# A change to a kernel

A Trainium2 kernel in raw Bass. Each change is traced through the code before it is run; then its result is given, and at the end why.

## The inputs

From the reference program:

~~~python
kernel_name = 'mk_dlrm_tower_d1_rec_r8_b570c2'
~~~

The reference program's inputs, by name, type and shape:

~~~text
dense_ctx: float32 [1024, 16]
ids: int32 [1024, 40]
tbl_0: float32 [125000, 16]
tbl_1: float32 [125000, 16]
tbl_2: float32 [1000, 16]
tbl_3: float32 [125000, 16]
tbl_4: float32 [1250, 16]
tbl_5: float32 [125000, 16]
tbl_6: float32 [125000, 16]
tbl_7: float32 [12500, 16]
tbl_8: float32 [1000, 16]
tbl_9: float32 [12500, 16]
tbl_10: float32 [12500, 16]
tbl_11: float32 [1000, 16]
tbl_12: float32 [125000, 16]
tbl_13: float32 [12500, 16]
tbl_14: float32 [125000, 16]
tbl_15: float32 [125000, 16]
tbl_16: float32 [125000, 16]
tbl_17: float32 [1250, 16]
tbl_18: float32 [1250, 16]
tbl_19: float32 [1000, 16]
tbl_20: float32 [125000, 16]
tbl_21: float32 [1250, 16]
tbl_22: float32 [1000, 16]
tbl_23: float32 [1250, 16]
tbl_24: float32 [1250, 16]
tbl_25: float32 [125000, 16]
tbl_26: float32 [12500, 16]
tbl_27: float32 [12500, 16]
tbl_28: float32 [1250, 16]
tbl_29: float32 [125000, 16]
tbl_30: float32 [125000, 16]
tbl_31: float32 [125000, 16]
tbl_32: float32 [1000, 16]
tbl_33: float32 [1250, 16]
tbl_34: float32 [12500, 16]
tbl_35: float32 [1000, 16]
tbl_36: float32 [1000, 16]
tbl_37: float32 [1000, 16]
tbl_38: float32 [1000, 16]
tbl_39: float32 [1000, 16]
W_top1: float32 [400, 512]
b_top1: float32 [512]
W_top2: float32 [512, 256]
b_top2: float32 [256]
W_top3: float32 [256, 1]
L0_rec_k0: float32 [128, 40, 40]
L0_rec_k1: float32 [128, 128, 40]
L0_rec_k2: float32 [128, 128, 40]
~~~

## The kernel

This version passes the check below. Parts that the changes do not touch are left out, as marked.

~~~python
from contextlib import ExitStack
import concourse.bass as bass
from concourse import mybir
F32 = mybir.dt.float32
F32R = mybir.dt.float32r
I32 = mybir.dt.int32
ALU = mybir.AluOpType
ACT = mybir.ActivationFunctionType
AX = mybir.AxisListType
P = 128
M, D = 40, 16
BATCH = 1024
QC = 512
QB = QC // D
QUADS = BATCH // QB
BB = P // D
JB = QC // P
BLOCKS = QUADS * JB
TB = P // BB
PARTIES = [*((first, 2 * TB) for first in range(0, BLOCKS - 2 * TB, 2 * TB)),
           (BLOCKS - 2 * TB, TB), (BLOCKS - TB, TB)]
ENDS = [first + size for first, size in PARTIES]
PARTY = max(size for first, size in PARTIES)
PARTY_OF_BLOCK = [i for i, (first, size) in enumerate(PARTIES) for k in range(size)]
MC = QC // P
CHUNKS = M // MC
M1 = M + 1
UNITS = [(0, 0, QC // 2), (0, QC // 2, QC // 2), *((n, 0, QC) for n in range(1, QUADS))]
UNIT_OF_BLOCK = [v for v, (n, at, cols) in enumerate(UNITS) for j in range(cols // P)]
UNIT_OF_QUAD = [1, *range(2, QUADS + 1)]
PACK = P // QB
EACH = M // PACK
HALF_PACK, HALF_EACH = 2 * PACK, EACH // 2
TURNS = 3
GP = TURNS * M
GROUPS = (M // 2 + 1) // TURNS
FIRST = GROUPS
ROWS = M + M // 2
HALF_ROWS = M + M // 2 + M // 10
PAIRS = ((0, 2), (2, 4), (4, 6), (6, 7))
HALF_PARTS = (0, 2, 4, 7)
NA = [5] * BLOCKS
NA[2:10:2] = [4] * 4
NA[BLOCKS - 2:] = [6, 7]
ND = [CHUNKS - n for n in NA]
YA, YD = 2, 3
RING = 8
A_LIST = [(b, a) for b in range(BLOCKS) for a in range(NA[b])]
V_LIST = [(b, c) for b in range(BLOCKS) for c in range(ND[b])]
A_AT = {chunk: i for i, chunk in enumerate(A_LIST)}
V_AT = {chunk: i for i, chunk in enumerate(V_LIST)}
SUMS_BEFORE = [sum(max(n - 1, 0) for n in NA[:b]) for b in range(BLOCKS + 1)]
AHEAD = [CHUNKS - n for n in ND]
# ... lines 54 to 56 left out
LATE_SUMS = 5
def slots():
    out, at = [], 0
    for b in range(BLOCKS):
        ahead = A_LIST[at:at + AHEAD[b]]
        at += len(ahead)
        size = max(ND[b] + len(ahead), CHUNKS)
        row, v = [], 0
        for u in range(size):
            if v < -(-(u + 1) * ND[b] // size):
                row.append(("V", b, v))
                v += 1
            elif ahead:
                row.append(("A", *ahead.pop(0)))
            else:
                row.append(None)
        assert v == ND[b] and not ahead
        out.append(row)
    assert at == len(A_LIST)
    return out
SLOTS = slots()
_times = [b + a / NA[b] for b, a in A_LIST] + [BLOCKS]
GATHERS_AT = [min((QUADS - 2) * EACH, 3 + int(_t * EACH / JB) + min(int(_t / 2), EACH - 3)) for _t in _times]
FRONT = {"first": (-24,), "pair": (-20, -13, -6, 2), "layer1": (1, 3, 5, 7, 8, 10, 11), "scalars": (17,),
         "ec": (17,), "x1_high": (12,), "x1_low": (13,), "z1": (14,)}
FRONT_OF_2 = {"first": (1,), "pair": (3, 6, 9, 11), "layer1": (9, 11, 13, 15, 17, 19, 20), "scalars": (4,),
              "ec": (5,), "x1_high": (21,), "x1_low": (22,), "z1": (23,)}
FRONT_OF_3 = {"first": (-8,), "pair": (-6, -2, 2, 6), "layer1": (1, 3, 5, 7, 8, 10, 11), "scalars": (-3,),
              "ec": (-3,), "x1_high": (12,), "x1_low": (13,), "z1": (14,)}
FRONT_OF_4 = {**FRONT, "first": (-17,), "pair": (-15, -11, -6, 2)}
FRONT_OF_HALF = {"first": ((0, 5),), "pair": ((0, 6), (0, 7), (0, 8), (0, 9)),
                 "layer1": ((0, 9), (0, 10), (0, 10), (0, 11), (0, 11), (1, 0), (1, 0)), "scalars": ((0, 8),),
                 "ec": ((0, 9),), "x1_high": ((1, 1),), "x1_low": ((1, 2),), "z1": ((1, 3),)}
FRONT_OF_1 = {"first": ((1, 8),), "pair": ((1, 9), (2, 0), (2, 1), (2, 3)),
              "layer1": ((2, 2), (2, 3), (2, 4), (2, 6), (2, 7), (2, 9), (2, 9)), "scalars": ((2, 0),),
              "ec": ((2, 1),), "x1_high": ((2, 10),), "x1_low": ((3, 0),), "z1": ((3, 2),)}
FRONTS = {2: FRONT_OF_2, 3: FRONT_OF_3, 4: FRONT_OF_4}
GB = 2
GRAMS = BLOCKS // GB
HALF = P // 2
HB = BB // 2
TURNED_AT = GB * HB * M1
MERGE_AT, MERGE_LATE_AT = 1, 4
GRAM_PLACES = [(GB * n + 3, 7) for n in range(GRAMS - 1)]
GRAM_PLACES[0:2] = (4, 6), (6, 9)
GRAM_AT = {at: n for n, at in enumerate(GRAM_PLACES)}
L3_FROM, L3_PARTS = 29, 14
Z_AFTER = L3_FROM + L3_PARTS
def chunks_after(b, u):
    ended = sum(end <= b for end in ENDS[:-1])
    return ended - 1, (b - ENDS[ended - 1] + 1) * CHUNKS + u if ended else -1
def place(name, i, v):
    if v <= 2:
        return (FRONT_OF_HALF, FRONT_OF_1)[v - 1][name][i]
    n = v - 1
    return divmod((n - 1) * JB * CHUNKS + FRONTS.get(n, FRONT)[name][i], CHUNKS)
STEPS_AT = {}
for _name in FRONT:
    for _v in range(1, len(UNITS)):
        for _i in range(len(FRONT[_name])):
            STEPS_AT.setdefault(place(_name, _i, _v), []).append((_name, _i, _v))
def grams_before(at):
    return sum(gram < at for gram in GRAM_PLACES)
def front_steps(b, u):
    return STEPS_AT.get((b, u), ())
def cin_tower(nc, e_rows, e_half, dense_t, ids, base, table, w1, b1, w2, b2, w3, k0_first, k0_second, k1_t, k2_t, out):
    B = BATCH
    H1, H2 = w1.shape[1], w2.shape[1]
    F1, F2 = H1 // P, H2 // P
    DC = dense_t.shape[0]
    with ExitStack() as ctx:
        def sb(name, shape, dt=F32):
            return ctx.enter_context(nc.sbuf_tensor(name, shape, dt))
        def shared(name, shape):
            with nc.sbuf_tensor(name, shape, F32) as tensor:
                pass
            return tensor, sb(name + "_late", shape, F32R)
        def sem(name):
            return ctx.enter_context(nc.semaphore(name))
# ... lines 136 to 139 left out
        rotated_odd, rotated_late = shared("rotated1", [P, GROUPS + 1, QC])
        rotated = [rotated_even, rotated_odd]
        k0s = sb("k0s", [GP, GROUPS, P])
        x1h = [sb(f"x1h{i}", [P, QC], F32R) for i in range(2)]
        x1l = [sb(f"x1l{i}", [P, QC], F32R) for i in range(2)]
        ec = [sb(f"ec{i}", [P, JB, M]) for i in range(4)]
# ... lines 146 to 153 left out
        sums = partial[:, :, MC:2 * MC, :].rearrange("p a k o -> p a (k o)")
        x2 = [sb(f"x2{i}", [P, P]) for i in range(2 * GB)]
        mask = sb("mask", [P, BB])
        ebd = [sb(f"ebd{i}", [P, JB, BB, M1]) for i in range(2)]
        G = sb("G", [P, M1, PARTY * BB])
        k1_raw = G[:].rearrange("p m b -> p (m b)")[:, 0:M * P]
        ident = sb("ident", [P, P])
        z = [sb(f"z{i}", [P, B]) for i in range(3)]
        late = rotated[0][:].rearrange("p g c -> p (g c)")
        w1z = late[:, 0:3 * H1].rearrange("p (k n) -> p k n", k=3)
        w2s = late[:, 3 * H1:3 * H1 + F1 * H2].rearrange("p (k n) -> p k n", k=F1)
# ... lines 165 to 170 left out
        def mlp_operands(k1_part):
            sizes = (3 * H1, F1 * H2, F2, H1, B)
            ends = [sum(sizes[:n + 1]) for n in range(len(sizes))]
            rows = (P, P, P, DC, DC)
            return [k1_part[0:p, end - size:end] for p, size, end in zip(rows, sizes, ends)]
        operands = [w1z_flat, w2_flat, w3s[:], w1d, dense]
        operands_hi, operands_lo = mlp_operands(k1h), mlp_operands(k1l)
        def pieces(buffer):
            return [buffer[:, first:first + QC] for first in range(0, buffer.shape[1], QC)]
        free = [*pieces(rotated_late[:].rearrange("p g c -> p (g c)")), x1h[0][:], x1h[1][:], x1l[0][:], x1l[1][:],
                *pieces(scaled_late[:].rearrange("p r c -> p (r c)")), *pieces(k2_late[:])]
        z_hi, z_lo = ([free[6 * half + 3 * part:6 * half + 3 * part + 3] for half in range(2)] for part in range(2))
        h_hi, h_lo = ([free[12 + 6 * part:12 + 6 * part + F1], free[12 + 6 * part + F1:12 + 6 * part + F1 + F2]]
                      for part in range(2))
        G_flat = G[:].rearrange("p m b -> p (m b)")
        relu = [G_flat[:, (F1 + F2 + n) * QC:(F1 + F2 + n + 1) * QC] for n in range(3)]
        hidden = (F1, F2, 1)
        JOBS = [(half, layer, f) for half, layer in ((0, 0), (0, 1), (1, 0), (0, 2), (1, 1), (1, 2))
                for f in range(hidden[layer])]
        PARTS = [job for job in JOBS if job[1] < 2]
        y = partial[0:1, 0, :, :].rearrange("p k o -> p (k o)")
        def bank(name):
            return ctx.enter_context(nc.psum_tensor(name, [P, QC], F32))
        y_act = [bank(f"y_act{i}") for i in range(YA)]
        y_dve = [bank(f"y_dve{i}") for i in range(YD)]
        x1_ps, g_ps, f_ps = bank("x1_ps"), bank("g_ps"), bank("f_ps")
        k1_banks = [*y_act, *y_dve]
        mlp_banks = [*y_act, *y_dve, x1_ps, f_ps]
        ids_in, k0_in, k2_in, late_in = sem("ids_in"), sem("k0_in"), sem("k2_in"), sem("late_in")
        ids_first_in = sem("ids_first_in")
        k1_in = [sem(f"k1_in{part}") for part in range(CHUNKS // 2)]
        gathered = [sem(f"gathered{i}") for i in range(4)]
        stored = [sem(f"stored{i}") for i in range(3)]
        first_in = [sem(f"first_in{i}") for i in range(3)]
        groups_in = [sem(f"groups_in{i}") for i in range(2)]
        half_in = [sem(f"half_in{i}") for i in range(len(HALF_PARTS) - 1)]
        placed = [sem(f"placed{i}") for i in range(2)]
        out_done = sem("out_done")
        pool_const, ids_ready, sum_step = sem("pool_const"), sem("ids_ready"), sem("sum_step")
        scalars_turned, l1_step, ya_ready, yd_ready = (
            sem("scalars_turned"), sem("l1_step"), sem("ya_ready"), sem("yd_ready"))
        g_done, z3_done, mlp_done = sem("g_done"), sem("z3_done"), sem("mlp_done")
        k1h_ready, k1_copied, first_copied, ec_ready, x1h_ready = (
            sem("k1h_ready"), sem("k1_copied"), sem("first_copied"), sem("ec_ready"), sem("x1h_ready"))
        scaled_ready, g_out, z_out, mlp_out, split_high = (
            sem("scaled_ready"), sem("g_out"), sem("z_out"), sem("mlp_out"), sem("split_high"))
        k0_ready, k1l_ready, ebd_cleared, pair_ready = (
            sem("k0_ready"), sem("k1l_ready"), sem("ebd_cleared"), sem("pair_ready"))
        x1l_ready, z1_out, acc_step, x2_ready = sem("x1l_ready"), sem("z1_out"), sem("acc_step"), sem("x2_ready")
        split_low, h_high, h_low = sem("split_low"), sem("h_high"), sem("h_low")
        STORES, LOADS = 2, TURNS
        def lane(v, lanes):
            return lanes if v == 0 else UNITS[v][0] % lanes
        def gathered_count(v):
            n = UNITS[v][0]
            if v == 0:
                return 16 * HALF_EACH
            return 16 * (HALF_EACH if n % 3 == 0 else EACH) + 16 * EACH * (n // 3)
        def stored_count(v):
            return 16 * STORES * (1 if v == 0 else UNITS[v][0] // 2 + 1)
        def loaded_count(v):
            return 16 * LOADS * (1 if v == 0 else UNITS[v][0] // 2 + 1)
        def placed_count(n):
            return 16 * BB * (n // 2 + 1)
        def sums_count(b):
            return SUMS_BEFORE[b + 1]
        def used_count(i):
            b, a = A_LIST[i]
            return SUMS_BEFORE[b] + max(a, 1)
        def seeded_count(b):
            return MC * (V_AT[b, 0] + 1)
        def block_count(b):
            return MC * (V_AT[b, ND[b] - 1] + 1)
        LATE = 7 * 16
        K1_PARTS = CHUNKS // 2
        def e_rows_of(v):
            n, at, cols = UNITS[v]
            if v < 2:
                return e_half[v * HALF_ROWS:(v + 1) * HALF_ROWS, :]
            return e_rows[n * ROWS:(n + 1) * ROWS, :]
        def load_rows(engine, v, first_group, end_group, landed):
            n, at, cols = UNITS[v]
            for a in range(TURNS):
                dst = rotated[n % 2][a * M:(a + 1) * M, first_group:end_group, at:at + cols]
                rows = e_rows_of(v)
                row = 0 if first_group == FIRST else TURNS * first_group + a
                rows = rows[row:row + M, :]
                (down, _), (across, _) = rows.ap
                src = bass.AP(tensor=rows.tensor, offset=rows.offset,
                              ap=[[down, M], [TURNS * down, end_group - first_group], [across, cols]])
                engine.dma_start(dst, src).then_inc(landed, 16)
        block = ctx.enter_context(nc.Block())
        @block.sync
        def _(sp):
# ... lines 265 to 278 left out
            def load(v):
                n, at, cols = UNITS[v]
                sp.wait_ge(stored[lane(v, 2)], stored_count(v))
                if n >= 2:
                    sp.wait_ge(l1_step, GROUPS * (UNIT_OF_QUAD[n - 2] + 1))
                if v == 0:
                    for first, end, landed in zip(HALF_PARTS, HALF_PARTS[1:], half_in):
                        load_rows(sp, v, first, end, landed)
                else:
                    load_rows(sp, v, FIRST, FIRST + 1, first_in[lane(v, 2)])
                    load_rows(sp, v, 0, GROUPS, groups_in[lane(v, 2)])
            def place_diagonal(n):
                sp.wait_ge(ec_ready, UNIT_OF_QUAD[n] + 1)
                if n >= 2:
                    sp.wait_ge(g_done, JB // GB * (n - 1))
                for b in range(BB):
                    rows = slice(b * D, (b + 1) * D)
                    sp.dma_start(ebd[n % 2][rows, :, b, 0:M], ec[n % 4][rows, :, :]).then_inc(placed[n % 2], 16)
            ids_of = ids.rearrange("p (n g) -> p n g", g=EACH)
            sp.dma_start(ids_all[:, 0:1, :], ids_of[:, 0:1, :]).then_inc(ids_first_in, 16)
            sp.dma_start(base_sb[:], base.rearrange("p (k g) -> p k g", g=EACH)).then_inc(ids_first_in, 16)
            for part in range(K1_PARTS):
                cols = slice(part * 2 * QC, (part + 1) * 2 * QC)
                sp.dma_start(k1_raw[:, cols], k1_t[:, cols]).then_inc(k1_in[part], 16)
            sp.dma_start(k0s[:], k0_first).then_inc(k0_in, 16)
            sp.dma_start(k0b[:], k0_second).then_inc(k0_in, 16)
# ... lines 305 to 315 left out
            for n in range(QUADS):
# ... lines 317 to 321 left out
                if n == 1:
# ... lines 323 to 325 left out
                    sp.dma_start(b2s[:], b2).then_inc(late_in, 16)
            sp.wait_ge(l1_step, GROUPS * (len(UNITS) - 1))
            sp.dma_start(w1z, w1[0:3 * P, :].rearrange("(k p) n -> p k n", p=P)).then_inc(late_in, 16)
            sp.dma_start(w1d, w1[3 * P:3 * P + DC, :]).then_inc(late_in, 16)
# ... lines 330 to 334 left out
        SPLITS_OF_HALF = (len(operands_hi) + 3, len(operands_hi) + 6)
        @block.gpsimd
        def _(pool):
            def gather(n, g):
                if n >= 3 and g == 0:
                    pool.wait_ge(stored[(n - 3) % 2], stored_count(UNIT_OF_QUAD[n - 3]))
                pool.indirect_dma_start(e[n % 3][:, g * D:(g + 1) * D], None, table,
                                        bass.IndirectOffsetOnAxis(ap=ids_all[:, n, g:g + 1], axis=0))\
                    .then_inc(gathered[3 if n == 0 and g < HALF_EACH else n % 3], 16)
            nc.gpsimd.memset(mask[:], 1.0).then_inc(pool_const, 1)
            nc.gpsimd.memset(ident[:], 0.0).then_inc(pool_const, 1)
            pool.wait_ge(pool_const, 2)
            nc.gpsimd.affine_select(out=ident[:], in_=ident[:], compare_op=ALU.not_equal, fill=1.0, base=0,
                                    pattern=[[-1, P]], channel_multiplier=1).then_inc(pool_const, 1)
            nc.gpsimd.affine_select(out=mask[:], in_=mask[:], compare_op=ALU.is_ge, fill=0.0, base=0,
                                    pattern=[[-D, BB]], channel_multiplier=1).then_inc(pool_const, 1)
            pool.wait_ge(pool_const, 4)
            nc.gpsimd.affine_select(out=mask[:], in_=mask[:], compare_op=ALU.is_ge, fill=0.0, base=D - 1,
                                    pattern=[[D, BB]], channel_multiplier=-1).then_inc(pool_const, 1)
            pool.wait_ge(ids_first_in, 32)
            nc.gpsimd.tensor_tensor(ids_all[:, 0, :], ids_all[:, 0, :], base_sb[:, 0, :], ALU.add).then_inc(ids_ready, 1)
            pool.wait_ge(ids_ready, 1)
            for g in range(EACH):
                gather(0, g)
            pool.wait_ge(ids_in, 16)
            nc.gpsimd.tensor_tensor(ids_all[:, 1:QUADS, :], ids_all[:, 1:QUADS, :], base_sb[:, 1:2, :]
                                    .to_broadcast([P, QUADS - 1, EACH]), ALU.add).then_inc(ids_ready, 1)
            pool.wait_ge(ids_ready, 2)
            for g in range(EACH):
                gather(1, g)
            def add_chunk(i):
                b, a = A_LIST[i]
                pool.wait_ge(scaled_ready, i + 1)
                into = sums[:, b % 2, :]
                if a == 1:
                    if b >= 2 + LATE_SUMS:
                        pool.wait_ge(acc_step, seeded_count(b - 2))
                    elif b >= 2:
                        pool.wait_ge(x2_ready, b - 1)
                    first = scaled[:, (i - 1) % RING, :]
                else:
                    pool.wait_ge(sum_step, SUMS_BEFORE[b] + a - 1)
                    first = into
                nc.gpsimd.tensor_tensor(into, first, scaled[:, i % RING, :], ALU.add).then_inc(sum_step, 1)
            for i, (b, a) in enumerate(A_LIST):
                for q in range(GATHERS_AT[i - 1] if i else 0, GATHERS_AT[i]):
                    gather(2 + q // EACH, q % EACH)
                if a > 0:
                    add_chunk(i)
        @block.tensor
        def _(pe):
            def wait_g_ps(scalars_before, grams_before, parties_before):
                pe.wait_ge(ec_ready, scalars_before)
                if grams_before:
                    pe.wait_ge(g_out, grams_before)
                if parties_before:
                    pe.wait_ge(z_out, parties_before)
            def scalars(v):
                n, at, cols = UNITS[v]
                pe.wait_ge(first_in[lane(v, 2)], loaded_count(v))
                if v:
                    grams = grams_before(place("scalars", 0, v))
                    wait_g_ps(v, grams, sum(end < GB * grams for end in ENDS))
                for j in range(at // P, (at + cols) // P):
                    ins = nc.tensor.transpose(g_ps[:, TURNED_AT + j * M:TURNED_AT + (j + 1) * M], rotated[n % 2][0:M, FIRST, j * P:(j + 1) * P],
                                              ident[0:M, 0:M])
                ins.then_inc(scalars_turned, 1)
            def layer1(v, g):
                n, at, cols = UNITS[v]
                pe.wait_ge(pair_ready, len(PAIRS) * v + g // 2 + 1)
                if g == 0 and v:
                    pe.wait_ge(z1_out, v)
                    grams = grams_before(place("layer1", 0, v))
                    if grams:
                        pe.wait_ge(g_out, grams)
                nc.tensor.matmul(x1_ps[:, at:at + cols], k0s[:, g, :], rotated[n % 2][0:GP, g, at:at + cols],
                                 start=(g == 0), stop=(g == GROUPS - 1)).then_inc(l1_step, 1)
            def layer2(kind, b, c, met=set()):
                n, j, v = b // JB, b % JB, UNIT_OF_BLOCK[b]
                hi, lo = x1h[n % 2][:, j * P:(j + 1) * P], x1l[n % 2][:, j * P:(j + 1) * P]
                if v not in met:
                    met.add(v)
                    pe.wait_ge(x1h_ready, v + 1)
                    pe.wait_ge(x1l_ready, v + 1)
                if kind == "A":
                    i, u = A_AT[b, c], c
                    if i >= YA:
                        pe.wait_ge(scaled_ready, i - YA + 1)
                    dst, ready = y_act[i % YA], ya_ready
                else:
                    i, u = V_AT[b, c], NA[b] + c
                    if i >= YD:
                        pe.wait_ge(acc_step, MC * (i - YD + 1))
                    dst, ready = y_dve[i % YD], yd_ready
                cols = slice(u * QC, (u + 1) * QC)
                nc.tensor.matmul(dst[:], hi, k1h[:, cols], start=True, stop=False)
                nc.tensor.matmul(dst[:], hi, k1l[:, cols], start=False, stop=False)
                nc.tensor.matmul(dst[:], lo, k1h[:, cols], start=False, stop=True).then_inc(ready, 1)
            def gram(n):
                last = GB * n + GB - 1
                pe.wait_ge(x2_ready, last + 1)
                pe.wait_ge(placed[last // JB % 2], placed_count(last // JB))
                at = GRAM_PLACES[n] if n < len(GRAM_PLACES) else (BLOCKS, 0)
                wait_g_ps(1 + sum(at > place("scalars", 0, v) for v in range(1, len(UNITS))), n, PARTY_OF_BLOCK[GB * n])
                units = 1 + sum(at > place("layer1", GROUPS - 1, v) for v in range(1, len(UNITS)))
                assert units == 1 + sum(at > place("layer1", 0, v) for v in range(1, len(UNITS)))
                pe.wait_ge(z1_out, units)
                for i in range(GB):
                    b = GB * n + i
                    for half, bank in enumerate((g_ps, x1_ps)):
                        rows, samples = slice(half * HALF, (half + 1) * HALF), slice(half * HB, (half + 1) * HB)
                        ins = nc.tensor.matmul(bank[:, i * HB * M1:(i + 1) * HB * M1], x2[b % (2 * GB)][rows, :],
                                               ebd[b // JB % 2][rows, b % JB, samples, :].rearrange("p b m -> p (b m)"),
                                               start=True, stop=True)
                ins.then_inc(g_done, 1)
            def layer3(i, first_field, end_field):
                samples = PARTIES[i][1] * BB
                if first_field == 0:
                    pe.wait_ge(g_out, ENDS[i] // GB)
                    at = GRAM_PLACES[ENDS[i] // GB - 1] if ENDS[i] < BLOCKS else (BLOCKS, 0)
                    pe.wait_ge(ec_ready, 1 + sum(at >= place("scalars", 0, v) for v in range(1, len(UNITS))))
                    if i == 0:
                        pe.wait_ge(k2_in, 16)
                for m in range(first_field, end_field):
                    ins = nc.tensor.matmul(g_ps[:, 0:samples], k2[:, m * P:(m + 1) * P], G[:, m, 0:samples],
                                           start=(m == 0), stop=(m == M - 1))
                if end_field == M:
                    ins.then_inc(z3_done, 1)
            pe.wait_ge(pool_const, 5)
            scalars(0)
            pe.wait_ge(k0_ready, 1)
            for g in range(GROUPS):
                layer1(0, g)
            pe.wait_ge(k1l_ready, CHUNKS)
            for b in range(BLOCKS):
                for u, chunk in enumerate(SLOTS[b]):
                    if chunk is not None:
                        layer2(*chunk)
                    for name, i, v in front_steps(b, u):
                        if name == "scalars":
                            scalars(v)
                    if (b, u) in GRAM_AT:
                        gram(GRAM_AT[b, u])
                    party, passed = chunks_after(b, u)
                    if L3_FROM <= passed < L3_FROM + L3_PARTS:
                        layer3(party, *(M * (passed - L3_FROM + k) // L3_PARTS for k in range(2)))
                    for name, i, v in front_steps(b, u):
                        if name == "layer1":
                            layer1(v, i)
            gram(GRAMS - 1)
            layer3(len(PARTIES) - 1, 0, M)
            (w1h, w2h, w3h, w1dh, dense_h), (w1l, w2l, w3l, w1dl, dense_l) = operands_hi, operands_lo
            for done, (half, layer, f) in enumerate(JOBS):
                if done >= len(mlp_banks):
                    pe.wait_ge(mlp_out, done - len(mlp_banks) + 1)
                ps = mlp_banks[done % len(mlp_banks)][0:P if layer < 2 else 1, :]
                if layer == 0:
                    pe.wait_ge(split_low, SPLITS_OF_HALF[half])
                    cols = slice(half * QC, (half + 1) * QC)
                    factors = [(w1h[:, i * H1 + f * P:i * H1 + (f + 1) * P], w1l[:, i * H1 + f * P:i * H1 + (f + 1) * P],
                                z_hi[half][i], z_lo[half][i]) for i in range(3)]
                    factors.append((w1dh[:, f * P:(f + 1) * P], w1dl[:, f * P:(f + 1) * P],
                                    dense_h[:, cols], dense_l[:, cols]))
                else:
                    wh, wl, size = (w2h, w2l, H2) if layer == 1 else (w3h, w3l, 1)
                    width = min(P, size)
                    factors = [(wh[:, i * size + f * width:i * size + (f + 1) * width],
                                wl[:, i * size + f * width:i * size + (f + 1) * width],
                                h_hi[layer - 1][i], h_lo[layer - 1][i]) for i in range(hidden[layer - 1])]
                for i, (wh_i, wl_i, in_hi, in_lo) in enumerate(factors):
                    if layer and f == 0:
                        pe.wait_ge(h_low, PARTS.index((half, layer - 1, i)) + 1)
                    nc.tensor.matmul(ps, wh_i, in_hi, start=(i == 0), stop=False)
                    nc.tensor.matmul(ps, wl_i, in_hi, start=False, stop=False)
                    ins = nc.tensor.matmul(ps, wh_i, in_lo, start=False, stop=(i == len(factors) - 1))
                ins.then_inc(mlp_done, 1)
        @block.scalar
        def _(act):
            def copy_first(v):
                n, at, cols = UNITS[v]
                act.wait_ge(first_in[lane(v, 2)], loaded_count(v))
                if v:
                    act.wait_ge(pair_ready, len(PAIRS) * v)
                nc.scalar.copy(f_ps[0:GP, 0:cols], rotated[n % 2][0:GP, FIRST, at:at + cols]).then_inc(first_copied, 1)
            def take_scalars(v):
                n, at, cols = UNITS[v]
                act.wait_ge(scalars_turned, v + 1)
                if v and place("scalars", 0, v) in GRAM_AT:
                    act.wait_ge(g_done, GRAM_AT[place("scalars", 0, v)] + 1)
                if n >= 4:
                    act.wait_ge(acc_step, block_count(JB * (n - 3) - 1))
                    act.wait_ge(placed[n % 2], placed_count(n - 4))
                first, end = at // P, (at + cols) // P
                nc.scalar.copy(ec[n % 4][:, first:end, :], g_ps[:, TURNED_AT + first * M:TURNED_AT + end * M]
                               .rearrange("p (j m) -> p j m", m=M))\
                    .then_inc(ec_ready, 1)
            def take_x1(v):
                n, at, cols = UNITS[v]
                act.wait_ge(l1_step, GROUPS * (v + 1))
                nc.scalar.copy(x1h[n % 2][:, at:at + cols], x1_ps[:, at:at + cols]).then_inc(x1h_ready, 1)
            def scale_chunk(b, a):
                i, n, j = A_AT[b, a], b // JB, b % JB
                act.wait_ge(ya_ready, i + 1)
                if a == 0:
                    act.wait_ge(ec_ready, UNIT_OF_BLOCK[b] + 1)
                if i >= RING:
                    act.wait_ge(sum_step, used_count(i - RING))
                for k in range(MC):
                    m = a * MC + k
                    ins = nc.scalar.activation(scaled[:, i % RING, k * P:(k + 1) * P], y_act[i % YA][:, k * P:(k + 1) * P],
                                               ACT.Copy, scale=ec[n % 4][:, j, m:m + 1])
                ins.then_inc(scaled_ready, 1)
            def take_gram(n):
                act.wait_ge(g_done, n + 1)
                i = PARTY_OF_BLOCK[GB * n]
                first = (GB * n - PARTIES[i][0]) * BB
                if first == 0 and n:
                    act.wait_ge(z3_done, i)
                into = G[:, :, first:first + GB * BB].rearrange("p m (i h b) -> p h i b m", i=GB, h=2)
                for half, bank in enumerate((g_ps, x1_ps)):
                    ins = nc.scalar.copy(into[:, half], bank[:, 0:GB * HB * M1].rearrange("p (i b m) -> p i b m", i=GB, m=M1))
                ins.then_inc(g_out, 1)
            def take_z(i):
                first, size = PARTIES[i]
                samples = slice(first * BB, (first + size) * BB)
                act.wait_ge(g_out, ENDS[i] // GB)
                nc.scalar.copy(z[1][:, samples], G[:, M, 0:size * BB])
                act.wait_ge(z3_done, i + 1)
                nc.scalar.copy(z[2][:, samples], g_ps[:, 0:size * BB]).then_inc(z_out, 1)
            for part in range(CHUNKS):
                cols = slice(part * QC, (part + 1) * QC)
                act.wait_ge(k1_in[part * K1_PARTS // CHUNKS], 16)
                nc.scalar.copy(k1h[:, cols], k1_raw[:, cols]).then_inc(k1h_ready, 1)
                if part >= len(k1_banks):
                    act.wait_ge(k1l_ready, part - len(k1_banks) + 1)
                nc.scalar.copy(k1_banks[part % len(k1_banks)][:], k1_raw[:, cols]).then_inc(k1_copied, 1)
                if part == CHUNKS - 1:
                    act.wait_ge(stored[lane(0, 2)], stored_count(0))
                    load_rows(act, 0, FIRST, FIRST + 1, first_in[lane(0, 2)])
            copy_first(0)
            take_scalars(0)
            take_x1(0)
            for b in range(BLOCKS):
                for u, chunk in enumerate(SLOTS[b]):
                    if chunk is not None and chunk[0] == "A":
                        scale_chunk(*chunk[1:])
                    if (b, u) in GRAM_AT:
                        take_gram(GRAM_AT[b, u])
                    party, passed = chunks_after(b, u)
                    if passed == Z_AFTER:
                        take_z(party)
                    for name, i, v in front_steps(b, u):
                        if name == "first":
                            copy_first(v)
                        elif name == "ec":
                            take_scalars(v)
                        elif name == "x1_high":
                            take_x1(v)
            take_gram(GRAMS - 1)
            act.wait_ge(late_in, LATE)
            for source, hi in zip(operands, operands_hi):
                nc.scalar.copy(hi, source).then_inc(split_high, 1)
            act.wait_ge(z1_out, len(UNITS))
            for half in range(2):
                if half == 1:
                    take_z(len(PARTIES) - 1)
                    act.wait_ge(z_out, len(PARTIES))
                for i in range(3):
                    nc.scalar.copy(z_hi[half][i], z[i][:, half * QC:(half + 1) * QC]).then_inc(split_high, 1)
            for done, (half, layer, f) in enumerate(JOBS):
                act.wait_ge(mlp_done, done + 1)
                ps = mlp_banks[done % len(mlp_banks)]
                if layer == 2:
                    nc.scalar.copy(y[:, half * QC:(half + 1) * QC], ps[0:1, :]).then_inc(mlp_out, 1)
                    continue
                part = PARTS.index((half, layer, f))
                if part >= len(relu):
                    act.wait_ge(h_low, part - len(relu) + 1)
                bias = (b1s, b2s)[layer][:, f:f + 1]
                nc.scalar.activation(relu[part % len(relu)], ps[:], ACT.Relu, bias=bias).then_inc(mlp_out, 1)
        @block.vector
        def _(dve):
            def pair(v, i):
                n, at, cols = UNITS[v]
                first, end = PAIRS[i]
                if i == 0:
                    dve.wait_ge(first_copied, v + 1)
# ... lines 622 to 624 left out
                elif i == 0:
                    dve.wait_ge(groups_in[lane(v, 2)], loaded_count(v))
                rows = rotated[n % 2][0:GP, first:end, at:at + cols]
                own = f_ps[0:GP, 0:cols].rearrange("p (a c) -> p a c", a=1).to_broadcast([GP, end - first, cols])
                nc.vector.tensor_tensor(rows, own, rows, ALU.mult).then_inc(pair_ready, 1)
            def take_x1(v):
                n, at, cols = UNITS[v]
                dve.wait_ge(x1h_ready, v + 1)
                nc.vector.tensor_tensor(x1l[n % 2][:, at:at + cols], x1_ps[:, at:at + cols],
                                        x1h[n % 2][:, at:at + cols].bitcast(F32), ALU.subtract).then_inc(x1l_ready, 1)
            def take_z1(v):
                n, at, cols = UNITS[v]
                nc.vector.tensor_reduce(z[0][:, (n * QC + at) // D:(n * QC + at + cols) // D],
                                        x1_ps[:, at:at + cols].rearrange("p (b d) -> p b d", d=D),
                                        AX.X, ALU.add).then_inc(z1_out, 1)
            def sum_chunk(b, c):
                i, n, j = V_AT[b, c], b // JB, b % JB
                dve.wait_ge(yd_ready, i + 1)
                if c == 0:
                    dve.wait_ge(ec_ready, UNIT_OF_BLOCK[b] + 1)
                    if b >= LATE_SUMS:
                        dve.wait_ge(sum_step, sums_count(b))
# ... lines 647 to 661 left out
            def merge(b):
                dve.wait_ge(acc_step, block_count(b))
                if b >= 2 * GB:
                    dve.wait_ge(g_done, (b - 2 * GB) // GB + 1)
                if b < LATE_SUMS:
                    dve.wait_ge(sum_step, sums_count(b))
                terms = partial[:, b % 2, 0:2 * MC if b < LATE_SUMS else MC, :]
                nc.vector.tensor_reduce(x2[b % (2 * GB)][:], terms.rearrange("p k o -> p o k"), AX.X, ALU.add)\
                    .then_inc(x2_ready, 1)
# ... lines 671 to 677 left out
            for part in range(CHUNKS):
                cols = slice(part * QC, (part + 1) * QC)
                dve.wait_ge(k1h_ready, part + 1)
                dve.wait_ge(k1_copied, part + 1)
                nc.vector.tensor_tensor(k1l[:, cols], k1_banks[part % len(k1_banks)][:], k1h[:, cols].bitcast(F32),
                                        ALU.subtract).then_inc(k1l_ready, 1)
# ... lines 684 to 703 left out
            merge(BLOCKS - 1)
            dve.wait_ge(g_done, GRAMS)
            lows = list(zip(operands, operands_hi, operands_lo)) + [
                (z[i][:, half * QC:(half + 1) * QC], z_hi[half][i], z_lo[half][i]) for half in range(2) for i in range(3)]
# ... lines 708 to 710 left out
            for part, (half, layer, f) in enumerate(PARTS):
                dve.wait_ge(mlp_out, JOBS.index((half, layer, f)) + 1)
                full, hi = relu[part % len(relu)], h_hi[layer][f]
                if half:
                    dve.wait_ge(mlp_done, JOBS.index((0, layer + 1, hidden[layer + 1] - 1)) + 1)
                nc.vector.tensor_copy(hi, full).then_inc(h_high, 1)
                dve.wait_ge(h_high, part + 1)
                nc.vector.tensor_tensor(h_lo[layer][f], full, hi.bitcast(F32), ALU.subtract).then_inc(h_low, 1)
def kernel(**inputs):
# ... lines 720 to 737 left out
    first, second = [], []
# ... lines 739 to 755 left out
    ap = {k: nc.dram_tensor("in_" + k, v.shape, mybir.dt.from_np(v.dtype), kind="ExternalInput").ap()
          for k, v in arrays.items()}
    B = a["ids"].shape[0]
    out = nc.dram_tensor("out_y", (1, B), F32, kind="ExternalOutput").ap()
    e_rows = nc.dram_tensor("e_rows", (QUADS * ROWS, QC), F32, kind="Internal").ap()
    e_half = nc.dram_tensor("e_half", (2 * HALF_ROWS, QC // 2), F32, kind="Internal").ap()
# ... lines 762 to 766 left out
~~~

## The check

Each version is built for the chip and then run in the instruction-level simulator with its race detector on. The run must end, and the outputs must be finite and agree with the reference within bounds. A version can fail by a data race, a semaphore race, a deadlock, NaN or inf, wrong values, a read of memory that it has not written, or a refusal by the build. The simulator fills memory that was never written with NaN and refuses most reads of bytes that still belong to an earlier tile.

## Change 1, to the kernel above

~~~diff
--- before.py
+++ after.py
@@ -77,8 +77,8 @@
 SLOTS = slots()
 _times = [b + a / NA[b] for b, a in A_LIST] + [BLOCKS]
 GATHERS_AT = [min((QUADS - 2) * EACH, 3 + int(_t * EACH / JB) + min(int(_t / 2), EACH - 3)) for _t in _times]
-FRONT = {"first": (-24,), "pair": (-20, -13, -6, 2), "layer1": (1, 3, 5, 7, 8, 10, 11), "scalars": (17,),
-         "ec": (17,), "x1_high": (12,), "x1_low": (13,), "z1": (14,)}
+FRONT = {"first": (-23,), "pair": (-20, -13, -6, 2), "layer1": (1, 3, 5, 7, 8, 10, 11), "scalars": (16,),
+         "ec": (16,), "x1_high": (12,), "x1_low": (13,), "z1": (14,)}
 FRONT_OF_2 = {"first": (1,), "pair": (3, 6, 9, 11), "layer1": (9, 11, 13, 15, 17, 19, 20), "scalars": (4,),
               "ec": (5,), "x1_high": (21,), "x1_low": (22,), "z1": (23,)}
 FRONT_OF_3 = {"first": (-8,), "pair": (-6, -2, 2, 6), "layer1": (1, 3, 5, 7, 8, 10, 11), "scalars": (-3,),
@@ -91,15 +91,21 @@
               "layer1": ((2, 2), (2, 3), (2, 4), (2, 6), (2, 7), (2, 9), (2, 9)), "scalars": ((2, 0),),
               "ec": ((2, 1),), "x1_high": ((2, 10),), "x1_low": ((3, 0),), "z1": ((3, 2),)}
 FRONTS = {2: FRONT_OF_2, 3: FRONT_OF_3, 4: FRONT_OF_4}
-GB = 2
+GB = JB
 GRAMS = BLOCKS // GB
 HALF = P // 2
 HB = BB // 2
-TURNED_AT = GB * HB * M1
+LOWER = [("g", 0), ("g", 1), ("g", 2), ("f", 0)]
+UPPER = [("f", 1), ("x1", 0), ("x1", 1), ("x1", 2)]
+UPPER_BLOCKS = [3, 0, 1, 2]
+TURNED_AT = 2 * HB * M1
+TURNED_IN_G = 4
 MERGE_AT, MERGE_LATE_AT = 1, 4
-GRAM_PLACES = [(GB * n + 3, 7) for n in range(GRAMS - 1)]
-GRAM_PLACES[0:2] = (4, 6), (6, 9)
+GRAM_PLACES = [(GB * (n + 1) + 1, 6) for n in range(GRAMS - 1)]
+GRAM_PLACES[0] = (GB + 2, 5)
 GRAM_AT = {at: n for n, at in enumerate(GRAM_PLACES)}
+GRAM_TAKEN_AT = {divmod(b * CHUNKS + u + later, CHUNKS): (n, part)
+                 for n, (b, u) in enumerate(GRAM_PLACES) for part, later in enumerate((0, 2, 4))}
 L3_FROM, L3_PARTS = 29, 14
 Z_AFTER = L3_FROM + L3_PARTS
 def chunks_after(b, u):
@@ -195,6 +201,10 @@
         y_dve = [bank(f"y_dve{i}") for i in range(YD)]
         x1_ps, g_ps, f_ps = bank("x1_ps"), bank("g_ps"), bank("f_ps")
         k1_banks = [*y_act, *y_dve]
+        gram_banks = {"g": g_ps, "x1": x1_ps, "f": f_ps}
+        def turned_of(v):
+            bank = g_ps if UNITS[v][0] < TURNED_IN_G else f_ps
+            return bank[:, TURNED_AT:TURNED_AT + JB * M]
         mlp_banks = [*y_act, *y_dve, x1_ps, f_ps]
         ids_in, k0_in, k2_in, late_in = sem("ids_in"), sem("k0_in"), sem("k2_in"), sem("late_in")
         ids_first_in = sem("ids_first_in")
@@ -383,20 +393,20 @@
                     add_chunk(i)
         @block.tensor
         def _(pe):
-            def wait_g_ps(scalars_before, grams_before, parties_before):
-                pe.wait_ge(ec_ready, scalars_before)
-                if grams_before:
-                    pe.wait_ge(g_out, grams_before)
-                if parties_before:
-                    pe.wait_ge(z_out, parties_before)
+            def wait_turned(v, at):
+                pe.wait_ge(ec_ready, v)
+                grams = grams_before(at)
+                if grams:
+                    pe.wait_ge(g_out, grams)
+                if UNITS[v][0] >= TURNED_IN_G:
+                    pe.wait_ge(pair_ready, len(PAIRS) * (v + 1))
             def scalars(v):
                 n, at, cols = UNITS[v]
                 pe.wait_ge(first_in[lane(v, 2)], loaded_count(v))
                 if v:
-                    grams = grams_before(place("scalars", 0, v))
-                    wait_g_ps(v, grams, sum(end < GB * grams for end in ENDS))
+                    wait_turned(v, place("scalars", 0, v))
                 for j in range(at // P, (at + cols) // P):
-                    ins = nc.tensor.transpose(g_ps[:, TURNED_AT + j * M:TURNED_AT + (j + 1) * M], rotated[n % 2][0:M, FIRST, j * P:(j + 1) * P],
+                    ins = nc.tensor.transpose(turned_of(v)[:, j * M:(j + 1) * M], rotated[n % 2][0:M, FIRST, j * P:(j + 1) * P],
                                               ident[0:M, 0:M])
                 ins.then_inc(scalars_turned, 1)
             def layer1(v, g):
@@ -435,15 +445,23 @@
                 pe.wait_ge(x2_ready, last + 1)
                 pe.wait_ge(placed[last // JB % 2], placed_count(last // JB))
                 at = GRAM_PLACES[n] if n < len(GRAM_PLACES) else (BLOCKS, 0)
-                wait_g_ps(1 + sum(at > place("scalars", 0, v) for v in range(1, len(UNITS))), n, PARTY_OF_BLOCK[GB * n])
+                pe.wait_ge(ec_ready, 1 + sum(at > place("scalars", 0, v) for v in range(1, len(UNITS))
+                                             if UNITS[v][0] < TURNED_IN_G))
+                if n:
+                    pe.wait_ge(g_out, n)
+                if PARTY_OF_BLOCK[GB * n]:
+                    pe.wait_ge(z_out, PARTY_OF_BLOCK[GB * n])
                 units = 1 + sum(at > place("layer1", GROUPS - 1, v) for v in range(1, len(UNITS)))
                 assert units == 1 + sum(at > place("layer1", 0, v) for v in range(1, len(UNITS)))
                 pe.wait_ge(z1_out, units)
+                units = 1 + sum(at > place("pair", len(PAIRS) - 1, v) for v in range(1, len(UNITS)))
+                assert units == 1 + sum(at > place("first", 0, v) for v in range(1, len(UNITS)))
+                pe.wait_ge(pair_ready, len(PAIRS) * units)
                 for i in range(GB):
-                    b = GB * n + i
-                    for half, bank in enumerate((g_ps, x1_ps)):
+                    for half, j, (name, k) in ((0, i, LOWER[i]), (1, UPPER_BLOCKS[i], UPPER[i])):
+                        b = GB * n + j
                         rows, samples = slice(half * HALF, (half + 1) * HALF), slice(half * HB, (half + 1) * HB)
-                        ins = nc.tensor.matmul(bank[:, i * HB * M1:(i + 1) * HB * M1], x2[b % (2 * GB)][rows, :],
+                        ins = nc.tensor.matmul(gram_banks[name][:, k * HB * M1:(k + 1) * HB * M1], x2[b % (2 * GB)][rows, :],
                                                ebd[b // JB % 2][rows, b % JB, samples, :].rearrange("p b m -> p (b m)"),
                                                start=True, stop=True)
                 ins.then_inc(g_done, 1)
@@ -451,8 +469,6 @@
                 samples = PARTIES[i][1] * BB
                 if first_field == 0:
                     pe.wait_ge(g_out, ENDS[i] // GB)
-                    at = GRAM_PLACES[ENDS[i] // GB - 1] if ENDS[i] < BLOCKS else (BLOCKS, 0)
-                    pe.wait_ge(ec_ready, 1 + sum(at >= place("scalars", 0, v) for v in range(1, len(UNITS))))
                     if i == 0:
                         pe.wait_ge(k2_in, 16)
                 for m in range(first_field, end_field):
@@ -525,7 +541,7 @@
                     act.wait_ge(acc_step, block_count(JB * (n - 3) - 1))
                     act.wait_ge(placed[n % 2], placed_count(n - 4))
                 first, end = at // P, (at + cols) // P
-                nc.scalar.copy(ec[n % 4][:, first:end, :], g_ps[:, TURNED_AT + first * M:TURNED_AT + end * M]
+                nc.scalar.copy(ec[n % 4][:, first:end, :], turned_of(v)[:, first * M:end * M]
                                .rearrange("p (j m) -> p j m", m=M))\
                     .then_inc(ec_ready, 1)
             def take_x1(v):
@@ -544,16 +560,21 @@
                     ins = nc.scalar.activation(scaled[:, i % RING, k * P:(k + 1) * P], y_act[i % YA][:, k * P:(k + 1) * P],
                                                ACT.Copy, scale=ec[n % 4][:, j, m:m + 1])
                 ins.then_inc(scaled_ready, 1)
-            def take_gram(n):
+            def take_gram(n, part):
                 act.wait_ge(g_done, n + 1)
                 i = PARTY_OF_BLOCK[GB * n]
                 first = (GB * n - PARTIES[i][0]) * BB
-                if first == 0 and n:
+                if first == 0 and n and part == 0:
                     act.wait_ge(z3_done, i)
                 into = G[:, :, first:first + GB * BB].rearrange("p m (i h b) -> p h i b m", i=GB, h=2)
-                for half, bank in enumerate((g_ps, x1_ps)):
-                    ins = nc.scalar.copy(into[:, half], bank[:, 0:GB * HB * M1].rearrange("p (i b m) -> p i b m", i=GB, m=M1))
-                ins.then_inc(g_out, 1)
+                if part == 0:
+                    nc.scalar.copy(into[:, :, GB - 1], f_ps[:, 0:2 * HB * M1].rearrange("p (h b m) -> p h b m", h=2, m=M1))
+                    return
+                half, bank = ((1, x1_ps), (0, g_ps))[part - 1]
+                ins = nc.scalar.copy(into[:, half, 0:GB - 1], bank[:, 0:(GB - 1) * HB * M1]
+                                     .rearrange("p (i b m) -> p i b m", i=GB - 1, m=M1))
+                if part == 2:
+                    ins.then_inc(g_out, 1)
             def take_z(i):
                 first, size = PARTIES[i]
                 samples = slice(first * BB, (first + size) * BB)
@@ -578,8 +599,8 @@
                 for u, chunk in enumerate(SLOTS[b]):
                     if chunk is not None and chunk[0] == "A":
                         scale_chunk(*chunk[1:])
-                    if (b, u) in GRAM_AT:
-                        take_gram(GRAM_AT[b, u])
+                    if (b, u) in GRAM_TAKEN_AT:
+                        take_gram(*GRAM_TAKEN_AT[b, u])
                     party, passed = chunks_after(b, u)
                     if passed == Z_AFTER:
                         take_z(party)
@@ -590,7 +611,8 @@
                             take_scalars(v)
                         elif name == "x1_high":
                             take_x1(v)
-            take_gram(GRAMS - 1)
+            for part in range(3):
+                take_gram(GRAMS - 1, part)
             act.wait_ge(late_in, LATE)
             for source, hi in zip(operands, operands_hi):
                 nc.scalar.copy(hi, source).then_inc(split_high, 1)
~~~

### Trace

1. The hunks in order.
   - FRONT: `first` goes -24→-23, `scalars` and `ec` 17→16.
   - `GB` goes 2→4, so `GRAMS` is 32 and `x2` has 8 tensors. New names are `LOWER`, `UPPER`, `UPPER_BLOCKS`, `TURNED_IN_G`. `GRAM_PLACES` has new values, and `GRAM_TAKEN_AT` has three parts per gram.
   - `gram_banks` and `turned_of` put turned scalars in g_ps for quads 0..3 and in f_ps from quad 4.
   - PE: `wait_turned` replaces `wait_g_ps`; `gram` gains a `pair_ready` wait and writes g_ps, x1_ps and f_ps; `layer3` loses its `ec_ready` wait.
   - ACT: `take_scalars` reads `turned_of`; `take_gram` is split into three parts, also at the tail.

2. Shapes. HB*M1 = 164 columns. g_ps and x1_ps hold three pieces each, columns 0..491 (1968 bytes). f_ps holds two, columns 0..327. `TURNED_AT` stays 328 and the turned area ends at 488. All fit one 2 KiB bank.

3. Does every block half reach its place in G? Lower blocks 0,1,2 go to g 0,1,2, and lower block 3 to f 0. Upper block 3 goes to f 1, and upper blocks 0,1,2 to x1 0,1,2. Part 0 copies f columns (h b m) to `into[:, :, 3]`; part 1 copies x1 to half 1, blocks 0..2; part 2 copies g to half 0, blocks 0..2. All eight are covered once, and each view has the partition dimension plus three.

4. Positions, as b*10+u. Gram 0 is at 65, gram 1 at 96, gram 2 at 136, and in general 40n+56. The last is at (128,0). ACT parts follow at +0, +2, +4. For n≥5, `first` is at 40(n-2)+17, the last pair at 40(n-1)+2, layer1 at 40(n-1)+1..11, scalars and ec at 40(n-1)+16.

5. Do the asserts hold? Gram 0 at 65: last pairs are at (0,9), (2,3), 51, and the next first is at 72, so both counts give 4. Gram 1 at 96: pairs end at 86, next first at 103, so both give 5. Gram 2 at 136: pairs end at 122, next first at 137, so both give 6. Later grams at residue 16 lie after residue 2 and before 17. The last gram counts all 33. The layer1 ranges 49..60, 81..91 and 121..131 contain no gram. The asserts hold.

6. Can gram matmuls hit f_ps while DVE reads it as `own`? `pe.wait_ge(pair_ready, len(PAIRS) * units)` closes that: 16 for gram 0, 132 for the last. The next copy_first is on ACT after part 0, which waits `g_done`. At gram 2, part 0 and ec are at 136 and copy_first(6) at 137. The Trainium skill calls ACT strict FIFO, so these reads precede that write.

7. Turned scalars. For quad 4 (v=5) at 136, PE waits ec_ready 5, g_out 2, and pair_ready 24. Transposes fill f_ps 328..487, then gram 2 fills 0..327. ACT waits g_done 3 before reading either, since place (13,6) is in `GRAM_AT`. For quad 31, scalars coincide with gram 29. Quad 3 uses g_ps at 77 and waits g_out 1. Gram 1 then overwrites g_ps through 491 after `ec_ready` 5; gram 0 waits 4. The narrowed ec wait loses nothing because f turned columns are disjoint from gram columns and every take waits for its gram.

8. x1_ps. Gram waits `z1_out`: 4, 5, 6, and 33 at the end. layer1 waits `g_out`, raised only by part 2, behind part 1 in ACT's FIFO. Gram 0's part 1 is at 67 and the next layer1 at 81. Closed.

9. g_ps and layer3. Party 0 ends at 32; gram 7 is at (33,6), layer3 at (33,9) through (35,2), take_z at (35,3), gram 8 at (37,6) with z_out 1. No later scalar transpose enters g_ps, so removing the layer3 `ec_ready` wait is sound. G overwrite is at part 0 of gram 8 with z3_done 1.

10. Does layer3 at (33,9) deadlock? PE waits g_out 8, while ACT raises it at (34,0), after that slot's chunk. In `slots()` u=0 always gives V, since ceil(ND/size) is 1, so ACT has no scale there. Chunks through (33,9) were issued before the wait. The copy_first at (33,7) needs pairs of the former unit, finished near 322. The same geometry holds at 64, 96 and 112. The last party uses three parts after the loop. No cycle is visible.

11. Reused buffers. x2 slots are b%8. merge(8) waits g_done 1 and merge(12) waits 2, matching grams reading blocks 0..3 and 4..7. place_diagonal(n) waits g_done n-1, which covers quad n-2's only gram. These grams fall at 65, 96 and 136, against 69, 97 and 137 formerly, so the SP queue is not held longer. The exact SP loop order is left out (lines 317 to 321).

12. Row tiles. K=64 halves occupy different row tiles, and the Trainium skill's PSUM page says different row tiles may not access one bank together. PE order is g0(lower), f1(upper), g1, x1_0, g2, x1_1, f0(lower), x1_2. f1 and f0 share f_ps with no semaphore between. Upper-tile matmuls x1_0 and x1_1 must stream after f1, and f0 starts after x1_1 starts; the Trainium skill's TensorE page has matmuls start and complete in program order. f1's stream is therefore over, with 164-column work between.

13. A closer neighbour is the last transpose (rows 0..39, f_ps), then g0 on the same rows, then f1 on upper rows. g0 cannot stream before the transpose has left that row tile, and f1 starts after g0. The margin is thin in drain time but ordered by the same in-order statement. This remains the main doubt, since a strict checker might demand a semaphore.

14. Tail. PE writes f_ps in the MLP only after waiting g_out 32 in the last layer3, which covers all three parts. Column, start-flag and accumulation groups stay whole: layer1 and layer3 are not split by a gram in their bank, and the transposes and gram matmuls are single-shot.

15. Space. x2 grows by 4*512 = 2048 bytes per partition. Several declarations are left out (136 to 139, 146 to 153, 165 to 170), so the total cannot be formed; the large visible buffers leave it plausible but not roomy.

16. Weighing. No certain fault follows from the printed lines. The riskiest new access is f_ps shared by `own`, turned scalars and gram pieces; it is closed by `pair_ready`, `g_done` before ACT's reads, and ACT's FIFO before copy_first. Remaining risks are the row-tile sharing of f_ps and unseen space. The forecast is a pass.

Verdict before the run: it passes the check (chance of passing: 72 in 100).

### Result

The version failed with a data race.

~~~text
PsumBankConflict: PSUM bank conflict (core 0): PE WRITE(f_ps) and the earlier PE WRITE(f_ps) both use PSUM bank 7, partitions 0-31, and nothing orders them: the earlier instruction is PE instruction #261 and engine PE is only synchronized with PE instructions through #253. PSUM collision: two Tensor Engine matmuls from different row tiles (stationary operands at SBUF partitions 64 and 0, tiling mode 64x128) write the same PSUM bank quadrant (partitions 0-127 and 0-127) without ordering. The PE array runs different row tiles of one tiling mode concurrently; on trn2 this is NRT error 1004 (PSUM_COLLISION) at 4 or more fp32 columns per matmul and silently wrong sums at 1-2 columns.
Prior Instruction I-3675 :  PE Matmult out=[dt.float32@f_ps_set+164:[[512, 128], [1, 164]]] in=[dt.float32@ebd0_set+85116:[[1312, 64], [1, 164]], dt.float32@x23_set+8192:[[128, 64], [1, 128]]] start_tensor_calc=True stop_tensor_calc=True tile_size=(64, 128) tile_position=(64, 0) 
Current Instruction I-3680 :  PE Matmult out=[dt.float32@f_ps_set:[[512, 128], [1, 164]]] in=[dt.float32@ebd0_set+984:[[1312, 64], [1, 164]], dt.float32@x23_set:[[128, 64], [1, 128]]] start_tensor_calc=True stop_tensor_calc=True tile_size=(64, 128) tile_position=(0, 0) 
~~~

## Trying a fix

Step 12 found it: #261 is f1, writing `f_ps_set+164` from rows 64; I-3680 is f0 from rows 0. Both lack the ordering that the checker requires. Step 13's transpose-to-f1 pair needs it too. Three banks cannot separate eight pieces by tile, so PE must wait on completions.

~~~diff
--- before.py
+++ after.py
@@ -221,4 +221,5 @@
             sem("scalars_turned"), sem("l1_step"), sem("ya_ready"), sem("yd_ready"))
         g_done, z3_done, mlp_done = sem("g_done"), sem("z3_done"), sem("mlp_done")
+        f_upper_done = sem("f_upper_done")
         k1h_ready, k1_copied, first_copied, ec_ready, x1h_ready = (
             sem("k1h_ready"), sem("k1_copied"), sem("first_copied"), sem("ec_ready"), sem("x1h_ready"))
@@ -462,7 +463,15 @@
                         b = GB * n + j
                         rows, samples = slice(half * HALF, (half + 1) * HALF), slice(half * HB, (half + 1) * HB)
+                        if name == "f":
+                            if half:
+                                pe.wait_ge(scalars_turned, 1 + sum(at >= place("scalars", 0, v)
+                                                                   for v in range(1, len(UNITS))))
+                            else:
+                                pe.wait_ge(f_upper_done, n + 1)
                         ins = nc.tensor.matmul(gram_banks[name][:, k * HB * M1:(k + 1) * HB * M1], x2[b % (2 * GB)][rows, :],
                                                ebd[b // JB % 2][rows, b % JB, samples, :].rearrange("p b m -> p (b m)"),
                                                start=True, stop=True)
+                        if name == "f" and half:
+                            ins.then_inc(f_upper_done, 1)
                 ins.then_inc(g_done, 1)
             def layer3(i, first_field, end_field):
~~~

Each f1 matmul now follows all earlier transposes through `scalars_turned`, and each f0 follows its f1 through `f_upper_done` at n + 1. Both increments precede their waits in PE order, so neither wait can deadlock; `at >=` counts scalars issued in the same slot. x1_2 still raises `g_done`. The next gram and transposes follow `g_out`. One semaphore is added. The main risk is a later fault, beyond gram 0, that the first message hid. Chance of passing: 83 in 100.

The patched version failed with a data race.

~~~text
RaceCondition: Single-core race (core 0)
WRITE(f_ps) without proper synchronization with prior op READ(f_ps) which is Activation instruction #331, but this WRITE is only synchronized with Activation instructions through #326.
Prior Instruction I-10702 : ACT TensorCopy wait:S[g_done]>=3 out=[dt.float32@G_set+88:[[10496, 128], [1, 8], [256, 41]]] in=[dt.float32@f_ps_set:[[512, 128], [1, 328]]] 
Current Instruction I-10717 : ACT TensorCopy wait:S[pair_ready]>=24 out=[dt.float32@f_ps_set:[[512, 120], [1, 512]]] in=[dt.float32@rotated1_set+3584:[[4096, 120], [1, 512]]]  update:S[first_copied]++1
~~~

### A second try, on top of the first

The first fault is gone, and a second that it hid now shows. At (13,6) ACT runs `take_gram(2, 0)`, #331, which waits `g_done` 3 and reads `f_ps` columns 0..327. At (13,7) `copy_first(6)` writes all 512 columns; its wait on `pair_ready` 24 does not cover #331, and ACT is ordered after itself only through #326. Step 6 relied on FIFO issue, which does not prove that the read has finished. The change's move of gram pieces into `f_ps` set this off. The turned scalars read by `take_scalars(5)` in the same slot need the same protection. `copy_first` must wait for both kinds of read: a new count raised by part 0, and `ec_ready` at v. Waiting there guards every overwrite, including gram 0 and 1, where other waits may have ordered it.

~~~diff
--- before.py
+++ after.py
@@ -221,5 +221,5 @@
             sem("scalars_turned"), sem("l1_step"), sem("ya_ready"), sem("yd_ready"))
         g_done, z3_done, mlp_done = sem("g_done"), sem("z3_done"), sem("mlp_done")
-        f_upper_done = sem("f_upper_done")
+        f_upper_done, f_out = sem("f_upper_done"), sem("f_out")
         k1h_ready, k1_copied, first_copied, ec_ready, x1h_ready = (
             sem("k1h_ready"), sem("k1_copied"), sem("first_copied"), sem("ec_ready"), sem("x1h_ready"))
@@ -541,4 +541,8 @@
                 if v:
                     act.wait_ge(pair_ready, len(PAIRS) * v)
+                    act.wait_ge(ec_ready, v)
+                    grams = grams_before(place("first", 0, v))
+                    if grams:
+                        act.wait_ge(f_out, grams)
                 nc.scalar.copy(f_ps[0:GP, 0:cols], rotated[n % 2][0:GP, FIRST, at:at + cols]).then_inc(first_copied, 1)
             def take_scalars(v):
@@ -578,5 +582,6 @@
                 into = G[:, :, first:first + GB * BB].rearrange("p m (i h b) -> p h i b m", i=GB, h=2)
                 if part == 0:
-                    nc.scalar.copy(into[:, :, GB - 1], f_ps[:, 0:2 * HB * M1].rearrange("p (h b m) -> p h b m", h=2, m=M1))
+                    nc.scalar.copy(into[:, :, GB - 1], f_ps[:, 0:2 * HB * M1].rearrange("p (h b m) -> p h b m", h=2, m=M1))\
+                        .then_inc(f_out, 1)
                     return
                 half, bank = ((1, x1_ps), (0, g_ps))[part - 1]
~~~

For v = 6 the waits are `ec_ready` 6 and `f_out` 3, both raised in the preceding slot, so #331 and the scalar read finish before the write. Every earlier `ec` place precedes `first` of the next unit, and part 0 of each counted gram precedes it too, so ACT never waits on its own future work. PE's later writes already follow `g_out` and `ec_ready`. One more semaphore is added; the remaining risk is a hidden fault in left-out lines or in the tail. Chance of passing: 82 in 100.

The patched version passed the check.

The pass confirms that the new orderings close both reported faults; the patched version was not run on a chip. The patch cures them. For v up to 5 the added `ec_ready` wait guards no `f_ps` read. The `scalars_turned` wait and `f_out` were not tested alone. In try 2, that `copy_first` must wait for both counts is too strong for the reported pair: `take_scalars(5)` comes after #331 in ACT's order, so `ec_ready` 6 already orders that read before the write. In try 1, "must wait" is too strong: bank choice was ruled out, not every other repair.

## Why change 1 failed

The deciding rule for the first fault is on the Trainium skill's PSUM page: different row tiles may not access one bank at the same time, and software must synchronize them. Before the change, gram kept its lower halves in `g_ps` and its upper halves in `x1_ps`.

The second rule, which the second message applies, is that a compute instruction's write over bytes that an earlier compute instruction of the same engine has read needs the read's completion to be ordered first; queue order does not count. Before the change ACT read `f_ps` only in the MLP at the end, after its last `copy_first`.

Chip harm from the first fault is unclear (not run). The skill reports error 1004 at 4 or more columns when such writes overlap, and these have 164. But two upper-tile matmuls lie between the pair, so actual overlap is doubtful, though no page guarantees the gap.

The trace in hindsight. Step 12 named the exact pair and the rule, then closed it with "f0 starts after x1_1 starts" and "f1's stream is therefore over". It took in-order start and completion, plus an estimate of streaming time, as synchronization. The TensorE page shows different row tiles running concurrently, about 4 ns apart. The printed `for i in range(GB)` loop holds no wait.

Step 13 repeats the error: "ordered by the same in-order statement". At gram 2 the quad 4 transposes write `f_ps` from rows starting at 0 and then f1 writes it from row 64. The narrowed `ec_ready` wait does not cover them. Step 7's reason, that the turned columns are disjoint from the gram columns, does not clear such a pair either, since the rule goes by bank and not by column. No run reported this pair, since the first try already made f1 wait on `scalars_turned`.

Step 6 made the same slip on ACT: "these reads precede that write" rests on strict FIFO, and step 16 counts it again as closed by "ACT's FIFO before copy_first". The question to ask was which wait or explicit drain on ACT, at or before `copy_first`, had shown the read complete.

To carry over. When a change regroups matmul outputs into banks, list every access to each bank, with the start partition of the stationary operand for each matmul write. Where two row tiles of one tiling mode write the same quadrant of a bank, require an explicit PE drain between them or a PE wait on a semaphore that shows the earlier write complete, raised by it or by something ordered after its completion; program order and matmuls in between do not count. Ask the same of a compute instruction's write over bytes that an earlier compute instruction of the same engine has read.
